# A change to a kernel

A Trainium2 kernel in raw Bass. Each change is traced through the code before it is run; then its result is given, and at the end why.

## The inputs

From the reference program:

~~~python
kernel_name = 'mk_xattn_ffn_d1_seqx_r8_f024b9'
~~~

The reference program's inputs, by name, type and shape:

~~~text
x: float32 [8, 256, 256]
ctx_512: float32 [8, 64, 64]
L0_xattn_Wq: float32 [256, 256]
L0_xattn_Wkv_expand: float32 [512, 64]
L0_xattn_Wout: float32 [256, 256]
L0_ffn_w1: float32 [1024, 256]
L0_ffn_g1: float32 [256]
L0_ffn_w2: float32 [1024, 256]
L0_ffn_g2: float32 [256]
L0_ffn_w3: float32 [256, 1024]
L0_ffn_g3: float32 [1024]
~~~

## The kernel

This version passes the check below. Parts that the changes do not touch are left out, as marked.

~~~python
import concourse.bass as bass
from concourse import mybir
from contextlib import ExitStack
fp32 = mybir.dt.float32
bf16 = mybir.dt.bfloat16
i16 = mybir.dt.int16
ALU = mybir.AluOpType
ACT = mybir.ActivationFunctionType
AX = mybir.AxisListType
P = 128
ROUND = 1.5 * 2.0 ** 23
INT_BIAS = 0x4080
MASKED = -3.0e38
def need(engine, semaphore, value):
    if isinstance(value, int) and value <= 0:
        return
    engine.wait_ge(semaphore, value)
def build_program(nc, x_d, ctx_d, wq_d, wkv_d, wout_d, w1_d, g1_d, w2_d, g2_d, w3_d, g3_d, out_d):
    B, S, D = x_d.shape
    SK, L = ctx_d.shape[1:]
    H = w1_d.shape[0]
    NH = 16
    HD = D // NH
    TB = S // P
    DC = D // P
    HC = H // P
    HPC = NH // DC
    PR = HPC // 2
    BD = TB * D
    NT = B * TB
    WN = H * D // P
    BLK = WN // P
    stack = ExitStack()
    with stack:
# ... lines 35 to 38 left out
        def sem(name):
            return stack.enter_context(nc.semaphore(name))
        x_sb = sb("x_sb", [P, NT * D])
        wq_in = sb("wq_in", [P, DC, D])
        wout_in = sb("wout_in", [P, DC, D])
# ... lines 44 to 47 left out
        g3b = sb("g3b", [P, H])
        ident = sb("ident", [P, P])
        ident_h = sb("ident_h", [P, P], bf16)
        ones = sb("ones", [P, P])
        mask_h = sb("mask_h", [P, HPC, SK], bf16)
        head_of = sb("head_of", [P, HPC])
        key_half = sb("key_half", [P, 2])
        wqT = sb("wqT", [P, DC, D])
        woutT = sb("woutT", [P, DC, D])
        wkvT = sb("wkvT", [L, 2 * D])
        ctxT = sb("ctxT", [L, B, 2, SK])
        kT = sb("kT", [P, DC, B * SK])
        v_all = sb("v_all", [P, B, D])
        k_diag = sb("k_diag", [P, DC, HPC, SK])
# ... lines 62 to 70 left out
        nrm = sb("nrm", [P, TB, D])
        nT = sb("nT", [P, DC, S])
        qT = sb("qT", [P, DC, S])
        row_max = sb("row_max", [P, TB, NH])
        probs = sb("probs", [P, TB, NH * SK])
        row_sum = sb("row_sum", [P, TB, NH])
        recip = sb("recip", [P, TB, NH])
        recip_w = sb("recip_w", [P, TB, D])
        probsT = sb("probsT", [P, 2 * PR, S])
        recipT = sb("recipT", [P, DC, S])
        attnT = sb("attnT", [P, DC, S])
        abs_sum = sb("abs_sum", [P, 3])
        w_s = sb("w_s", [P, 3])
        w_tmp = sb("w_tmp", [P, 8, 3])
        w_inv = sb("w_inv", [P, 3])
        w_ln = sb("w_ln", [P, 3])
        w_ath = sb("w_ath", [P, 3])
        w_tanh = sb("w_tanh", [P, WN])
        w_tern = sb("w_tern", [P, WN], bf16)
        wT = sb("wT", [P, 3 * WN], bf16)
        wide = bank("wide", 2048)
# ... lines 92 to 99 stand in the diff
            "wqT_done", "ctxT_done", "wkvT_done", "kT_done", "v_done", "woutT_done"))
        wqT_set, ctxT_set, wkvT_set, kT_set, v_set, woutT_set = map(sem, (
            "wqT_set", "ctxT_set", "wkvT_set", "kT_set", "v_set", "woutT_set"))
        bn_done, stats_done, ve_done, rstd_done, nb_done, n_ready = map(sem, (
            "bn_done", "stats_done", "ve_done", "rstd_done", "nb_done", "n_ready"))
        nT_done, nT_ready, q_done, qT_ready, kp_ready, vp_ready = map(sem, (
# ... lines 106 to 112 stand in the diff
        abs_done, wsum_done, ws_step, inv_ready, ln_in, ln_out, ath_ready = map(sem, (
            "abs_done", "wsum_done", "ws_step", "inv_ready", "ln_in", "ln_out", "ath_ready"))
        tanh_ready, tern_ready, wT_done, wT_ready = map(sem, (
            "tanh_ready", "tern_ready", "wT_done", "wT_ready"))
        def live(b):
            return not isinstance(b, int) or b < B
        u = sb("u", [P, TB, 2, D])
# ... lines 120 to 129 left out
        dq_x = sb("dq_x", [P, B * TB * 2])
        d2_x = sb("d2_x", [P, B * TB * 2])
        round_c = sb("round_c", [P, 2])
        q_x = sb("q_x", [P, TB, 2, D])
        xqT = sb("xqT", [P, TB, 2, DC, P], bf16)
        gate = sb("gate", [P, 2, H])
        hh = sb("hh", [P, 2, H])
        sq_junk = sb("sq_junk", [P, H], bf16)
        sum_sq = sb("sum_sq", [P, 2])
        c_h = sb("c_h", [P, 2, H])
# ... lines 140 to 145 left out
        qs_h = sb("qs_h", [P, 2])
        dq_h = sb("dq_h", [P, 2])
        q_h = sb("q_h", [P, 2, H])
        hT = sb("hT", [P, 2, HC, P], bf16)
        y = sb("y", [P, 2, D])
        b_bn, b_stats, u_ready, b_ve, b_a, u_max_ready = map(sem, (
            "b_bn", "b_stats", "u_ready", "b_ve", "b_a", "u_max_ready"))
        um_scaled, mx_ready, rmx_ready, qsx_ready, dqx_ready, d2x_ready = map(sem, (
            "um_scaled", "mx_ready", "rmx_ready", "qsx_ready", "dqx_ready", "d2x_ready"))
        qx_ready, xT_done, xqT_ready = map(sem, ("qx_ready", "xT_done", "xqT_ready"))
        up1_done, up2_done, gate_ready, hh_ready, sq_ready, c_ready, cm_ready = map(sem, (
            "up1_done", "up2_done", "gate_ready", "hh_ready", "sq_ready", "c_ready", "cm_ready"))
        ms_ready, r_ready, ah_ready, mh_ready, rmh_ready, qsh_ready, dqh_ready = map(sem, (
            "ms_ready", "r_ready", "ah_ready", "mh_ready", "rmh_ready", "qsh_ready", "dqh_ready"))
        qh_ready, hT_done, hT_ready, down_done, y_ready = map(sem, (
            "qh_ready", "hT_done", "hT_ready", "down_done", "y_ready"))
        stored = (sem("stored_even"), sem("stored_odd"))
        def low_half(ap):
            return ap.bitcast(bf16).rearrange("p (n two) -> p n two", two=2)[:, :, 0]
        def schedule(engine, slot):
            for T in range(1, 2 * TB):
                slot(T, T % TB, T // TB)
            with engine.Fori(2, B - 2) as j:
                for t in range(TB):
                    slot(TB * j + t, t, j)
            for T in range(NT - 2 * TB, NT + 2):
# ... lines 172 to 177 stand in the diff
            @block.sync
            def _(sp):
                def load_x(b0, n):
                    return sp.dma_start(
                        x_sb[:, b0 * BD:(b0 + n) * BD].rearrange("p (n d) -> p n d", d=D),
                        x_d[b0:b0 + n].rearrange("b (t p) d -> p (b t) d", p=P))
                load_x(0, 1).then_inc(x0_in, 16)
# ... lines 185 to 195 stand in the diff
                def store(T, t):
                    need(sp, y_ready, T + 1)
                    sp.dma_start(out_d.rearrange("b s d -> (b s) d")[bass.ds(T * P, P), :],
                                 y[:, t, :]).then_inc(stored[t], 16)
                with sp.Fori(0, B) as j:
                    for t in range(TB):
                        store(TB * j + t, t)
                for t in range(TB):
                    sp.wait_ge(stored[t], 16 * B)
            @block.gpsimd
            def _(pool):
# ... lines 207 to 209 left out
                g.memset(head_of[:], 1.0).then_inc(ones_set, 1)
# ... lines 211 to 216 left out
                g.memset(round_c[:, 0:1], ROUND + INT_BIAS)
                g.memset(round_c[:, 1:2], -float(INT_BIAS))
                g.memset(ones[:], 1.0).then_inc(const_set, 1)
# ... lines 220 to 222 left out
                g.affine_select(out=mask_h[:], in_=mask_h[:], compare_op=ALU.is_ge, fill=MASKED, base=0,
                                pattern=[[0, HPC], [-1, SK]], channel_multiplier=1).then_inc(const_set, 1)
                g.affine_select(out=head_of[:], in_=head_of[:], compare_op=ALU.is_ge, fill=0.0, base=0,
                                pattern=[[-HD, HPC]], channel_multiplier=1).then_inc(ones_set, 1)
                g.affine_select(out=key_half[:, 0:1], in_=key_half[:, 0:1], compare_op=ALU.is_ge, fill=0.0,
                                base=SK - 1, pattern=[[0, 1]], channel_multiplier=-1)
                g.affine_select(out=key_half[:, 1:2], in_=key_half[:, 1:2], compare_op=ALU.is_ge, fill=0.0,
                                base=-SK, pattern=[[0, 1]], channel_multiplier=1)
                pool.wait_ge(ones_set, 5)
                g.affine_select(out=head_of[:], in_=head_of[:], compare_op=ALU.is_ge, fill=0.0, base=HD - 1,
                                pattern=[[HD, HPC]], channel_multiplier=-1).then_inc(const_set, 1)
                def norm(b):
                    need(pool, stats_done, b + 1)
                    g.tensor_tensor(out=ln_ve[:], in0=ln_mv[:, :, 1], in1=ln_eps[:], op=ALU.add).then_inc(ve_done, 1)
                    need(pool, ve_done, b + 1)
                    need(pool, n_ready, b)
                    g.tensor_tensor(out=ln_rstd[:], in0=ln_ve[:], in1=neg_half[:], op=ALU.pow).then_inc(rstd_done, 1)
                    need(pool, rstd_done, b + 1)
                    g.tensor_tensor(out=ln_nb[:], in0=ln_mv[:, :, 0], in1=ln_rstd[:], op=ALU.mult).then_inc(nb_done, 1)
                    need(pool, nb_done, 2 * b + 1)
# ... lines 243 to 249 stand in the diff
                            in1=head_of[:].unsqueeze(2).to_broadcast([P, HPC, SK]), op=ALU.mult)
                    last.then_inc(kp_ready, 1)
                def values(b):
                    need(pool, pv_done, b)
                    v = v_all[:].rearrange("p b d -> p (b d)")[:, bass.ds(b * D, D)]
                    g.tensor_tensor(
                        out=v_pair[:], in0=v.rearrange("p (n h d) -> p n h d", h=2, d=HD),
                        in1=key_half[:].unsqueeze(1).unsqueeze(3).to_broadcast([P, 2 * PR, 2, HD]),
                        op=ALU.mult).then_inc(vp_ready, 1)
                pool.wait_ge(const_set, 3)
                norm(0)
                pool.wait_ge(kT_set, 2)
# ... lines 262 to 268 left out
                def iteration(j):
                    if live(j + 3):
                        norm(j + 3)
                    if live(j + 2):
                        keys(j + 2)
                    if live(j + 1):
                        values(j + 1)
                def factor(b):
                    need(pool, b_stats, b + 1)
                    g.tensor_tensor(out=fb_ve[:], in0=fb_mv[:, :, 1], in1=one_eps[:], op=ALU.mult).then_inc(b_ve, 1)
                    need(pool, b_ve, 2 * b + 1)
                    g.tensor_tensor(out=fb_ve[:], in0=fb_ve[:], in1=eps_eps[:], op=ALU.add).then_inc(b_ve, 1)
                    need(pool, b_ve, 2 * b + 2)
                    g.tensor_tensor(out=fb_a[:], in0=fb_ve[:], in1=neg_half[:], op=ALU.pow).then_inc(b_a, 1)
                def root(T, t):
# ... lines 284 to 287 left out
                    g.tensor_tensor(out=a_h[:, t:t + 1], in0=r_h[:, t:t + 1], in1=dq_x[:, bass.ds(2 * T + 1, 1)],
                                    op=ALU.mult).then_inc(ah_ready, 1)
                def gained(T, t):
                    need(pool, hh_ready, T + 1)
                    need(pool, qh_ready, T - 1)
# ... lines 293 to 299 stand in the diff
                iteration(0)
                with pool.Fori(1, 4) as j:
                    iteration(j)
                iteration(4)
                iteration(5)
                pool.wait_ge(g_ld, 48)
                factor(0)
                iteration(6)
# ... lines 308 to 311 left out
            def _(pe):
# ... lines 313 to 315 left out
                def square_T(bank_, w):
                    for kc in range(DC):
                        for oc in range(DC):
                            last = transpose(bank_[:, (kc * DC + oc) * P:(kc * DC + oc + 1) * P],
                                             w[:, oc, kc * P:(kc + 1) * P])
                    return last
                def values_of(b):
                    for n in range(2):
                        last = nc.tensor.matmul((bank4 if b % 4 == 0 else bank7)[:, n * D:(n + 1) * D], ctxT[:, b + n, :, :],
                                                wkvT[:, D:2 * D], start=True, stop=True)
                    last.then_inc(v_done, 1)
                def normT(b):
                    need(pe, n_ready, b + 1)
                    for kc in range(DC):
                        for t in range(TB):
                            last = transpose(bank6[:, kc * S + t * P:kc * S + (t + 1) * P],
                                             nrm[:, t, kc * P:(kc + 1) * P])
                    last.then_inc(nT_done, 1)
                def query(b):
                    need(pe, nT_ready, b + 1)
                    need(pe, rT_ready, b - 2)
                    for oc in range(DC):
                        for kc in range(DC):
                            last = nc.tensor.matmul(bank5[:, oc * S:(oc + 1) * S], wqT[:, kc, oc * P:(oc + 1) * P],
                                                    nT[:, kc, :], start=(kc == 0), stop=(kc == DC - 1))
                    last.then_inc(q_done, 1)
                def scores(b):
                    need(pe, shifted, 2 * b)
                    for c in range(DC):
                        nc.tensor.matmul(wide[:, c * 512:(c + 1) * 512], ident_h[:], mask_h[:],
# ... lines 346 to 351 stand in the diff
                            last = nc.tensor.matmul(wide[:, n * 512:(n + 1) * 512], qT[:, c, t * P:(t + 1) * P],
                                                    k_diag[:, c, :, :], start=(t == 1), stop=True)
                        last.then_inc(scores_done, 1)
                def probs_T(b, t):
                    need(pe, probs_ready, 2 * b + t + 1)
                    if t == 0 and live(b + 2):
# ... lines 358 to 365 left out
                def weigh(b):
# ... lines 367 to 369 left out
                    for c in range(DC):
# ... lines 371 to 397 left out
                pe.wait_ge(wq_ld, 16)
                square_T(bank7, wq_in).then_inc(wqT_done, 1)
                normT(0)
                pe.wait_ge(ctx_ld, 16)
# ... lines 402 to 404 left out
                pe.wait_ge(wkv_ld, 16)
                for n in range(2 * DC):
                    last = transpose(wide[0:L, n * P:(n + 1) * P], wkv_in[:, n, :])
# ... lines 408 to 412 left out
                for c in range(DC):
                    last = nc.tensor.matmul(wide[:, (2 + c) * 512:(3 + c) * 512], wkvT[:, c * P:(c + 1) * P],
# ... lines 415 to 418 left out
                pe.wait_ge(kT_set, 2)
                pe.wait_ge(cast_set, 1)
                pe.wait_ge(const_set, 3)
# ... lines 422 to 426 left out
                values_of(6)
                def iteration(j, i=None):
                    first = isinstance(j, int) and j == 0
# ... lines 430 to 441 stand in the diff
                    if i is not None:
# ... lines 443 to 460 stand in the diff
                iteration(5)
                def transposed(bank_, q, n):
                    return nc.tensor.matmul(bank_[:].bitcast(bf16)[:, n * P:(n + 1) * P], low_half(q), ident_h[:],
                                            is_transpose=True, start=True, stop=True)
                def tokens_T(b):
                    need(pe, xqT_ready, b)
                    for t in range(TB):
                        need(pe, qx_ready, 2 * b + t + 1)
                        for w in range(2):
# ... lines 470 to 489 stand in the diff
                    for n in range(HC):
                        last = transposed(bank5, q_h[:, t, n * P:(n + 1) * P], n)
                    last.then_inc(hT_done, 1)
                def down(T, t):
                    need(pe, hT_ready, T + 1)
                    need(pe, y_ready, T - 1)
                    w_cols = wT[:, 2 * WN:3 * WN].rearrange("p (o n k) -> p n o k", o=DC, k=P)
                    for n in range(HC):
                        last = nc.tensor.matmul(down_banks[t][:, 0:D], hT[:, t, n, :], w_cols[:, n, :, :],
# ... lines 499 to 512 stand in the diff
                probs_T(7, 1)
# ... lines 514 to 520 stand in the diff
                schedule(pe, slot)
            @block.scalar
            def _(act):
                a = nc.scalar
                def normalise(b):
                    need(act, nb_done, 2 * b + 2)
                    need(act, nT_done, b)
                    for t in range(TB):
                        last = a.activation(nrm[:, t, :], x_sb[:, tile_cols(b, t)], ACT.Identity,
                                            scale=ln_rstd[:, t:t + 1], bias=ln_nb[:, t:t + 1])
                    last.then_inc(n_ready, 1)
                def norm_T_copy(b):
                    need(act, nT_done, b + 1)
                    a.copy(nT[:].rearrange("p c s -> p (c s)"), bank6[:]).then_inc(nT_ready, 1)
                def query_copy(b):
                    need(act, q_done, b + 1)
                    need(act, scores_done, 2 * b)
                    a.copy(qT[:].rearrange("p c s -> p (c s)"), bank5[:]).then_inc(qT_ready, 1)
                def probs_T_copy(b, t):
                    for g in range(2):
                        need(act, pT_done, 4 * b + 2 * t + g + 1)
                        a.copy(probsT[:, g * PR:(g + 1) * PR, t * P:(t + 1) * P],
                               halves[g][:].rearrange("p (n s) -> p n s", s=P)).then_inc(pT_ready, 1)
                def recip_widen(b):
                    need(act, recip_ready, b + 1)
                    a.copy(recip_w[:].rearrange("p t (n d) -> p (t n) d", d=HD),
                           recip[:].rearrange("p t n -> p (t n)").unsqueeze(2).to_broadcast(
                               [P, TB * NH, HD])).then_inc(recip_wide, 1)
                def recip_T_copy(b):
                    need(act, rT_done, b + 1)
                    a.copy(recipT[:].rearrange("p c s -> p (c s)"), bank5[:]).then_inc(rT_ready, 1)
# ... lines 552 to 554 left out
                def abs_sums(i):
                    a.activation(wT[:, bass.ds(i * WN, WN)], w_in[:, bass.ds(i * WN, WN)], ACT.Abs,
                                 accum_out=abs_sum[:, bass.ds(i, 1)]).then_inc(abs_done, 1)
                def weight_tanh(i):
                    a.activation(w_tanh[:], w_in[:, bass.ds(i * WN, WN)], ACT.Tanh,
                                 scale=w_inv[:, bass.ds(i, 1)]).then_inc(tanh_ready, 1)
                act.dma_start(wq_in[:], wq_d.rearrange("(n p) l -> p n l", p=P)).then_inc(wq_ld, 16)
                normalise(0)
                norm_T_copy(0)
# ... lines 564 to 572 stand in the diff
                    a.copy(v_all[:, n:n + 2, :].rearrange("p b d -> p (b d)"), bank_[:]).then_inc(v_set, 1)
                exponentials(0, 0)
                exponentials(0, 1)
                normalise(2)
                def iteration(j, meanwhile=None):
                    if not isinstance(j, int) or j:
                        recip_T_copy(j - 1)
                    if live(j + 2):
                        norm_T_copy(j + 2)
                    if meanwhile is not None:
# ... lines 583 to 588 stand in the diff
                    if live(j + 2):
                        query_copy(j + 2)
# ... lines 591 to 604 stand in the diff
                iteration(4)
                act.wait_ge(ln_in, 1)
                a.activation(w_ln[:], w_ln[:], ACT.Ln).then_inc(ln_out, 1)
                iteration(5)
                act.wait_ge(const_set, 3)
                def quantise(T, t):
                    need(act, qsh_ready, T + 1)
                    need(act, hT_done, T - 1)
                    a.activation(q_h[:, t, :], c_h[:, t, :], ACT.Identity, scale=qs_h[:, t:t + 1],
                                 bias=round_c[:, 0:1]).then_inc(qh_ready, 1)
                def tokens_T_copy(b):
                    need(act, xT_done, b + 1)
                    need(act, up2_done, 2 * b)
                    a.activation(xqT[:].rearrange("p t w c k -> p (t w c k)"), bank6[:].bitcast(i16), ACT.Identity,
                                 bias=round_c[:, 1:2]).then_inc(xqT_ready, 1)
                def silu(T, t, b):
                    need(act, up1_done, T + 1)
                    need(act, dqx_ready, b + 1)
                    a.activation(gate[:, t, :], wide[:, 0:H], ACT.Silu,
                                 scale=dq_x[:, bass.ds(2 * T, 1)]).then_inc(gate_ready, 1)
                def square(T, t):
                    need(act, hh_ready, T + 1)
                    a.activation(sq_junk[:], hh[:, t, :], ACT.Square,
                                 accum_out=sum_sq[:, t:t + 1]).then_inc(sq_ready, 1)
                def hidden_T_copy(T, t):
                    need(act, hT_done, T + 1)
                    a.activation(hT[:, t, :, :].rearrange("p n k -> p (n k)"), bank5[:].bitcast(i16), ACT.Identity,
                                 bias=round_c[:, 1:2]).then_inc(hT_ready, 1)
                def slot(T, t, b):
                    if live_tile(T - 2):
# ... lines 635 to 646 stand in the diff
                probs_T_copy(6, 1)
                exponentials(7, 0)
                recip_T_copy(6)
                exponentials(7, 1)
                probs_T_copy(7, 0)
                probs_T_copy(7, 1)
                tokens_T_copy(0)
# ... lines 654 to 659 left out
            def _(dve):
                v = nc.vector
                def measure(b):
                    need(dve, stats_done, b)
                    need(dve, nb_done, 2 * b)
                    for t in range(TB):
                        v.bn_stats(ln_bn[:, t, :], x_sb[:, tile_cols(b, t)]).then_inc(bn_done, 1)
                    need(dve, bn_done, 2 * b + 2)
# ... lines 668 to 683 left out
                def sums(b, between=None):
                    for t in range(TB):
# ... lines 686 to 688 left out
                        v.tensor_reduce(out=row_sum[:, t, :], in_=probs[:, t, :].rearrange("p (n k) -> p n k", k=SK),
                                        op=ALU.add, axis=AX.X).then_inc(sums_ready, 1)
                    need(dve, sums_ready, 2 * b + 2)
                    v.reciprocal(recip[:], row_sum[:]).then_inc(recip_ready, 1)
                def divide(b):
                    need(dve, pv_done, b + 1)
                    need(dve, rT_ready, b + 1)
                    v.tensor_tensor(attnT[:].rearrange("p c s -> p (c s)"), bank4[:],
                                    recipT[:].rearrange("p c s -> p (c s)"), ALU.mult).then_inc(attnT_ready, 1)
                def residual(b):
                    need(dve, wo_done, b + 1)
                    cols = bass.ds(b * BD, BD)
                    v.tensor_tensor(x_sb[:, cols], bank4[:], x_sb[:, cols], ALU.add).then_inc(bank4_free, 1)
                def ternary(i):
                    need(dve, tanh_ready, i + 1)
                    v.tensor_scalar(w_tern[:], w_tanh[:], ROUND, ROUND, ALU.add, ALU.subtract).then_inc(tern_ready, 1)
                def weights_T_copy(i):
                    need(dve, wT_done, i + 1)
                    v.tensor_copy(wT[:, bass.ds(i * WN, WN)], wide[:].bitcast(bf16)[:, 0:WN]).then_inc(wT_ready, 1)
                dve.wait_ge(ident_set, 1)
                v.tensor_copy(ident_h[:], ident[:]).then_inc(cast_set, 1)
                dve.wait_ge(x0_in, 16)
# ... lines 711 to 713 left out
                v.tensor_scalar(wqT[:].rearrange("p c s -> p (c s)"), bank7[:], float(HD) ** -0.5, None,
                                ALU.mult).then_inc(wqT_set, 1)
                dve.wait_ge(ctxT_done, 1)
                v.tensor_copy(ctxT[:], bank4[0:L, :].rearrange("p (b k) -> p b k", k=SK).unsqueeze(2).to_broadcast(
                    [L, B, 2, SK])).then_inc(ctxT_set, 1)
                dve.wait_ge(wkvT_done, 1)
# ... lines 720 to 725 stand in the diff
                                  (bank4 if b % 4 == 0 else bank7)[:]).then_inc(v_set, 1)
# ... lines 727 to 733 stand in the diff
                maximum(0, 1)
# ... lines 735 to 742 stand in the diff
                        divide(j - 1)
                    sums(j)
                    if i is not None:
                        ternary(i)
                    if meanwhile is not None:
                        meanwhile()
                    if live(j + 3):
                        measure(j + 3)
                    if live(j + 1):
                        maximum(j + 1, 0)
                    if live(j + 3):
                        aggregate(j + 3)
                    if live(j + 1):
                        maximum(j + 1, 1)
                    if not first:
                        residual(j - 1)
                    if live(j + 1):
                        shift(j + 1, 0)
                        shift(j + 1, 1)
# ... lines 762 to 777 stand in the diff
                step(v.tensor_tensor(sq, w_s[:], w_s[:], ALU.mult))
                step(v.tensor_scalar(poly, sq, 1.0 / 13, None, ALU.mult))
                for n in (11, 9, 7, 5, 3):
                    step(v.scalar_tensor_tensor(out=poly, in0=poly, scalar=1.0 / n, in1=sq, op0=ALU.add, op1=ALU.mult))
                step(v.scalar_tensor_tensor(out=poly, in0=poly, scalar=1.0, in1=w_s[:], op0=ALU.add, op1=ALU.mult))
                step(v.tensor_scalar(one_minus, w_s[:], -1.0, 1.0, ALU.mult, ALU.add))
                step(v.reciprocal(one_minus, one_minus))
                step(v.tensor_scalar(small, w_s[:], 0.25, None, ALU.is_lt))
                v.scalar_tensor_tensor(out=w_ln[:], in0=w_s[:], scalar=1.0, in1=one_minus, op0=ALU.add,
                                       op1=ALU.mult).then_inc(ln_in, 1)
# ... lines 788 to 791 left out
                def aggregate_sum(b):
                    for t in range(TB):
                        last = v.bn_aggr(fb_mv[:, t, :], fb_bn[:, t, :])
                    last.then_inc(b_stats, 1)
# ... lines 796 to 806 left out
                def scales_1(b):
                    need(dve, b_a, b + 1)
                    need(dve, u_max_ready, b + 1)
                    v.tensor_tensor(m_x[:], u_max[:], fb_a[:].unsqueeze(2).to_broadcast([P, TB, 2]),
                                    ALU.mult).then_inc(um_scaled, 1)
# ... lines 812 to 814 left out
                def scales_3(b):
                    need(dve, mx_ready, b + 1)
                    v.reciprocal(rm_x[:], m_x[:]).then_inc(rmx_ready, 1)
                    v.tensor_tensor(dq_x[:, bass.ds(b * 2 * TB, 2 * TB)].rearrange("p (t w) -> p t w", w=2), m_x[:],
                                    w_ath[:, 0:2].unsqueeze(1).to_broadcast([P, TB, 2]),
                                    ALU.mult).then_inc(dqx_ready, 1)
                def scales_4(b):
                    cols = bass.ds(b * 2 * TB, 2 * TB)
                    need(dve, rmx_ready, b + 1)
                    v.scalar_tensor_tensor(out=qs_x[:], in0=rm_x[:], scalar=127.0,
                                           in1=fb_a[:].unsqueeze(2).to_broadcast([P, TB, 2]), op0=ALU.mult,
                                           op1=ALU.mult).then_inc(qsx_ready, 1)
                    need(dve, dqx_ready, b + 1)
                    v.scalar_tensor_tensor(out=d2_x[:, cols], in0=dq_x[:, cols], scalar=1.0 / H, in1=dq_x[:, cols],
                                           op0=ALU.mult, op1=ALU.mult).then_inc(d2x_ready, 1)
                def quantise(b):
                    need(dve, qsx_ready, b + 1)
                    need(dve, xT_done, b)
                    for t in range(TB):
                        for w in range(2):
                            last = v.tensor_scalar(q_x[:, t, w, :], u[:, t, w, :], qs_x[:, t, w:w + 1],
                                                   ROUND + INT_BIAS, ALU.mult, ALU.add)
                        last.then_inc(qx_ready, 1)
                def gated(T, t):
# ... lines 839 to 844 stand in the diff
                                    ALU.mult, ALU.add).then_inc(ms_ready, 1)
                def hidden_max(T, t):
                    need(dve, c_ready, T + 1)
                    v.tensor_reduce(out=c_max[:, t:t + 1], in_=c_h[:, t, :], op=ALU.max, axis=AX.X,
                                    apply_absolute_value=True).then_inc(cm_ready, 1)
                def hidden_clip(T, t):
                    one = slice(t, t + 1)
                    need(dve, cm_ready, T + 1)
                    need(dve, ah_ready, T + 1)
                    v.tensor_scalar(m_h[:, one], c_max[:, one], a_h[:, one], 1e-4, ALU.mult, ALU.max).then_inc(mh_ready, 1)
                def hidden_recip(T, t):
                    one = slice(t, t + 1)
                    need(dve, mh_ready, T + 1)
                    v.reciprocal(rm_h[:, one], m_h[:, one]).then_inc(rmh_ready, 1)
                    v.tensor_scalar(dq_h[:, one], m_h[:, one], w_ath[:, 2:3], None, ALU.mult).then_inc(dqh_ready, 1)
                def hidden_scale(T, t):
                    one = slice(t, t + 1)
                    need(dve, rmh_ready, T + 1)
                    v.tensor_scalar(qs_h[:, one], rm_h[:, one], a_h[:, one], 127.0, ALU.mult, ALU.mult).then_inc(qsh_ready, 1)
                def finish(T, t, b):
# ... lines 865 to 867 left out
                    v.scalar_tensor_tensor(out=y[:, t, :], in0=down_banks[t][:, 0:D], scalar=dq_h[:, t:t + 1],
                                           in1=x_sb[:, bass.ds(T * D, D)], op0=ALU.mult,
                                           op1=ALU.add).then_inc(y_ready, 1)
                def slot(T, t, b):
                    front = t == 0 and live(b + 1)
                    if live_tile(T):
                        gated(T, t)
                    if live_tile(T - 1):
                        hidden_clip(T - 1, 1 - t)
                    if front:
# ... lines 878 to 890 stand in the diff
                        centre(b + 2)
                    if live_tile(T):
                        mean_square(T, t)
                    if front:
# ... lines 895 to 903 stand in the diff
                    scales_1(b)
                    scales_2(b)
                    scales_3(b)
                    scales_4(b)
                    quantise(b)
                def log_branch():
                    dve.wait_ge(ln_out, 1)
                    step(v.tensor_scalar(log, w_ln[:], 0.5, None, ALU.mult))
                    step(v.tensor_tensor(diff, poly, log, ALU.subtract))
                    step(v.tensor_tensor(diff, diff, small, ALU.mult))
                    step(v.tensor_tensor(w_ath[:], log, diff, ALU.add))
                    v.tensor_scalar(w_ath[:], w_ath[:], 1.0 / 127, None, ALU.mult).then_inc(ath_ready, 1)
                iteration(5, meanwhile=log_branch)
                dve.wait_ge(g_ld, 48)
                measure_sum(0)
                aggregate_sum(0)
                centre(0)
                dve.wait_ge(ath_ready, 1)
                iteration(6)
# ... lines 923 to 949 left out
~~~

## The check

Each version is built for the chip and then run in the instruction-level simulator with its race detector on. The run must end, and the outputs must be finite and agree with the reference within bounds. A version can fail by a data race, a semaphore race, a deadlock, NaN or inf, wrong values, a read of memory that it has not written, or a refusal by the build. The simulator fills memory that was never written with NaN and refuses most reads of bytes that still belong to an earlier tile.

## Change 1, to the kernel above

~~~diff
--- before.py
+++ after.py
@@ -92,8 +92,9 @@
         bank4, bank5, bank6, bank7 = bank("bank4"), bank("bank5"), bank("bank6"), bank("bank7")
         halves = (bank6, bank7)
         down_banks = (bank4, bank7)
-        x0_in, x_in, wq_ld, ctx_ld, wkv_ld, wout_ld, w_ld, g_ld = map(sem, (
-            "x0_in", "x_in", "wq_ld", "ctx_ld", "wkv_ld", "wout_ld", "w_ld", "g_ld"))
+        x0_in, x12_in, x_in, wq_ld, ctx_ld, wkv_ld, wout_ld, g_ld = map(sem, (
+            "x0_in", "x12_in", "x_in", "wq_ld", "ctx_ld", "wkv_ld", "wout_ld", "g_ld"))
+        w_ld = [sem(f"w{i}_ld") for i in (1, 2, 3)]
         ones_set, const_set, ident_set, cast_set = map(sem, (
             "ones_set", "const_set", "ident_set", "cast_set"))
         wqT_done, ctxT_done, wkvT_done, kT_done, v_done, woutT_done = map(sem, (
@@ -106,7 +107,7 @@
             "nT_done", "nT_ready", "q_done", "qT_ready", "kp_ready", "vp_ready"))
         scores_done, max_ready, shifted, probs_ready, sums_ready, recip_ready = map(sem, (
             "scores_done", "max_ready", "shifted", "probs_ready", "sums_ready", "recip_ready"))
-        recip_wide = sem("recip_wide")
+        recip_wide, kp0_ready = sem("recip_wide"), sem("kp0_ready")
         pT_done, pT_ready, pv_done, rT_done, rT_ready, attnT_ready = map(sem, (
             "pT_done", "pT_ready", "pv_done", "rT_done", "rT_ready", "attnT_ready"))
         wo_done, bank4_free = sem("wo_done"), sem("bank4_free")
@@ -172,6 +173,8 @@
                 slot(T, T % TB, T // TB)
         def live_tile(T):
             return not isinstance(T, int) or 0 <= T < NT
+        def last_tile(T):
+            return isinstance(T, int) and T == NT - 1
         def tile_cols(b, t, n=D):
             return bass.ds(b * BD + t * D, n)
         with nc.Block() as block:
@@ -185,11 +188,12 @@
                 sp.dma_start(ctx_in[:], ctx_d.rearrange("b s l -> (b s) l").rearrange(
                     "(n p) l -> p n l", p=P)).then_inc(ctx_ld, 16)
                 sp.dma_start(wkv_in[:], wkv_d.rearrange("(n p) l -> p n l", p=P)).then_inc(wkv_ld, 16)
-                load_x(1, B - 1).then_inc(x_in, 16)
-                sp.dma_start(wout_in[:], wout_d.rearrange("(n p) l -> p n l", p=P)).then_inc(wout_ld, 16)
+                load_x(1, 2).then_inc(x12_in, 16)
                 for i, w in enumerate((w1_d, w2_d, w3_d)):
                     sp.dma_start(w_in[:, i * WN:(i + 1) * WN].rearrange("p (n c) -> p n c", c=w.shape[1]),
-                                 w.rearrange("(n p) c -> p n c", p=P)).then_inc(w_ld, 16)
+                                 w.rearrange("(n p) c -> p n c", p=P)).then_inc(w_ld[i], 16)
+                load_x(3, B - 3).then_inc(x_in, 16)
+                sp.dma_start(wout_in[:], wout_d.rearrange("(n p) l -> p n l", p=P)).then_inc(wout_ld, 16)
                 sp.dma_start(g12[:, 0, :], g1_d.partition_broadcast(P)).then_inc(g_ld, 16)
                 sp.dma_start(g12[:, 1, :], g2_d.partition_broadcast(P)).then_inc(g_ld, 16)
                 sp.dma_start(g3b[:], g3_d.partition_broadcast(P)).then_inc(g_ld, 16)
@@ -243,7 +247,7 @@
                     g.tensor_tensor(out=ln_nb[:], in0=ln_nb[:], in1=neg_one[:], op=ALU.mult).then_inc(nb_done, 1)
                 def keys(b):
                     need(pool, scores_done, 2 * b)
-                    for c in range(DC):
+                    for c in range(1 if isinstance(b, int) and b == 0 else DC):
                         last = g.tensor_tensor(
                             out=k_diag[:, c, :, :],
                             in0=kT[:, c, bass.ds(b * SK, SK)].unsqueeze(1).to_broadcast([P, HPC, SK]),
@@ -293,7 +297,8 @@
                     g.tensor_tensor(out=c_h[:, t, :], in0=hh[:, t, :], in1=g3b[:], op=ALU.mult).then_inc(c_ready, 1)
                 def slot(T, t, b):
                     if live_tile(T):
-                        gained(T, t)
+                        if not last_tile(T):
+                            gained(T, t)
                         root(T, t)
                     if t == 1 and live(b + 2):
                         factor(b + 2)
@@ -346,6 +351,8 @@
                                          start=True, stop=False)
                     need(pe, qT_ready, b + 1)
                     need(pe, kp_ready, b + 1)
+                    if isinstance(b, int) and b == 0:
+                        pe.wait_ge(kp0_ready, 1)
                     for t in range(TB):
                         for c in range(DC):
                             n = t * DC + c
@@ -430,12 +437,18 @@
                     if live(j + 1):
                         scores(j + 1)
                     if first:
+                        pe.wait_ge(inv_ready, 1)
                         normT(2)
                         pe.wait_ge(v_set, 4)
                     probs_T(j, 0)
-                    if not first:
+                    if first:
+                        pe.wait_ge(wout_ld, 16)
+                        square_T(bank5, wout_in).then_inc(woutT_done, 1)
+                    else:
                         project(j - 1)
                     probs_T(j, 1)
+                    if first:
+                        pe.wait_ge(woutT_set, 1)
                     if live(j + 2):
                         query(j + 2)
                     weigh(j)
@@ -443,18 +456,13 @@
                         need(pe, shifted, 2 * j + 4)
                         weights_T(i)
                     recip_T(j)
-                    if first:
-                        pe.wait_ge(wout_ld, 16)
-                        square_T(bank6, wout_in).then_inc(woutT_done, 1)
-                        pe.wait_ge(woutT_set, 1)
                     if live(j + 3):
                         normT(j + 3)
                     if i is not None:
                         need(pe, wT_ready, i + 1)
+                pe.wait_ge(abs_done, 3)
+                nc.tensor.matmul(bank6[:, 0:3], ones[:], abs_sum[:], start=True, stop=True).then_inc(wsum_done, 1)
                 iteration(0)
-                pe.wait_ge(abs_done, 3)
-                nc.tensor.matmul(bank7[:, 0:3], ones[:], abs_sum[:], start=True, stop=True).then_inc(wsum_done, 1)
-                pe.wait_ge(inv_ready, 1)
                 with pe.Fori(1, 4) as j:
                     iteration(j, j - 1)
                 iteration(4)
@@ -470,20 +478,19 @@
                             for c in range(DC):
                                 last = transposed(bank6, q_x[:, t, w, c * P:(c + 1) * P], (t * 2 + w) * DC + c)
                     last.then_inc(xT_done, 1)
-                def up(T, t, b):
-                    for w, done in ((0, up1_done), (1, up2_done)):
-                        if w == 0:
-                            need(pe, xqT_ready, b + 1)
-                            need(pe, gate_ready, T)
-                        else:
-                            need(pe, hh_ready, T)
-                        w_cols = wT[:, w * WN:(w + 1) * WN].rearrange("p (n c k) -> p n c k", c=DC, k=P)
-                        for n in range(H // 512):
-                            for c in range(DC):
-                                last = nc.tensor.matmul(wide[:, (w * 2 + n) * 512:(w * 2 + n + 1) * 512],
-                                                        xqT[:, t, w, c, :], w_cols[:, 4 * n:4 * n + 4, c, :],
-                                                        start=(c == 0), stop=(c == DC - 1))
-                        last.then_inc(done, 1)
+                def up(T, t, b, w):
+                    if w == 0:
+                        need(pe, xqT_ready, b + 1)
+                        need(pe, gate_ready, T)
+                    else:
+                        need(pe, hh_ready, T)
+                    w_cols = wT[:, w * WN:(w + 1) * WN].rearrange("p (n c k) -> p n c k", c=DC, k=P)
+                    for n in range(H // 512):
+                        for c in range(DC):
+                            last = nc.tensor.matmul(wide[:, (w * 2 + n) * 512:(w * 2 + n + 1) * 512],
+                                                    xqT[:, t, w, c, :], w_cols[:, 4 * n:4 * n + 4, c, :],
+                                                    start=(c == 0), stop=(c == DC - 1))
+                    last.then_inc((up1_done, up2_done)[w], 1)
                 def hidden_T(T, t):
                     need(pe, qh_ready, T + 1)
                     need(pe, hT_ready, T)
@@ -499,14 +506,16 @@
                                                 start=(n == 0), stop=(n == HC - 1))
                     last.then_inc(down_done, 1)
                 def slot(T, t, b):
-                    if t == 1 and live(b + 1):
-                        tokens_T(b + 1)
+                    if live_tile(T + 1):
+                        up(T + 1, 1 - t, b + t, 0)
                     if live_tile(T - 2):
                         down(T - 2, t)
                     if live_tile(T + 1):
-                        up(T + 1, 1 - t, b + t)
+                        up(T + 1, 1 - t, b + t, 1)
                     if live_tile(T - 1):
                         hidden_T(T - 1, 1 - t)
+                    if t == 0 and live(b + 1):
+                        tokens_T(b + 1)
                 iteration(6)
                 probs_T(7, 0)
                 project(6)
@@ -514,7 +523,8 @@
                 weigh(7)
                 tokens_T(0)
                 recip_T(7)
-                up(0, 0, 0)
+                up(0, 0, 0, 0)
+                up(0, 0, 0, 1)
                 project(7)
                 slot(0, 0, 0)
                 need(pe, bank4_free, B + 1)
@@ -564,9 +574,12 @@
                 query_copy(0)
                 act.wait_ge(kT_done, 1)
                 a.copy(kT[:, 1, :], wide[:, 1536:2048]).then_inc(kT_set, 1)
-                act.wait_ge(x_in, 16)
-                normalise(1)
-                norm_T_copy(1)
+                for i in range(3):
+                    if i == 2:
+                        normalise(1)
+                        norm_T_copy(1)
+                    act.wait_ge(w_ld[i], 16)
+                    abs_sums(i)
                 query_copy(1)
                 for n, bank_ in ((4, bank4), (6, bank7)):
                     act.wait_ge(v_done, n // 2 + 1)
@@ -583,6 +596,9 @@
                         meanwhile()
                     recip_widen(j)
                     probs_T_copy(j, 0)
+                    if isinstance(j, int) and j == 0:
+                        act.wait_ge(woutT_done, 1)
+                        a.copy(woutT[:].rearrange("p c s -> p (c s)"), bank5[:]).then_inc(woutT_set, 1)
                     probs_T_copy(j, 1)
                     if live(j + 3):
                         normalise(j + 3)
@@ -591,14 +607,7 @@
                     if live(j + 1):
                         exponentials(j + 1, 0)
                         exponentials(j + 1, 1)
-                def first_abs_sums():
-                    act.wait_ge(w_ld, 48)
-                    abs_sums(0)
-                iteration(0, first_abs_sums)
-                abs_sums(1)
-                abs_sums(2)
-                act.wait_ge(woutT_done, 1)
-                a.copy(woutT[:].rearrange("p c s -> p (c s)"), bank6[:]).then_inc(woutT_set, 1)
+                iteration(0)
                 act.wait_ge(inv_ready, 1)
                 with act.Fori(1, 4) as j:
                     iteration(j, lambda: weight_tanh(j - 1))
@@ -635,12 +644,12 @@
                         hidden_T_copy(T - 2, t)
                     if live_tile(T):
                         square(T, t)
-                    if t == 1 and live(b + 1):
-                        tokens_T_copy(b + 1)
                     if live_tile(T + 1):
                         silu(T + 1, 1 - t, b + t)
-                    if live_tile(T - 1):
+                    if live_tile(T - 1) and not last_tile(T - 1):
                         quantise(T - 1, 1 - t)
+                    if t == 0 and live(b + 1):
+                        tokens_T_copy(b + 1)
                 recip_T_copy(5)
                 recip_widen(6)
                 probs_T_copy(6, 0)
@@ -720,6 +729,10 @@
                 v.tensor_copy(wkvT[:], wide[0:L, 0:512]).then_inc(wkvT_set, 1)
                 dve.wait_ge(kT_done, 1)
                 v.tensor_copy(kT[:, 0, :], wide[:, 1024:1536]).then_inc(kT_set, 1)
+                dve.wait_ge(const_set, 3)
+                dve.wait_ge(kT_set, 2)
+                v.tensor_tensor(k_diag[:, 1, :, :], kT[:, 1, 0:SK].unsqueeze(1).to_broadcast([P, HPC, SK]),
+                                head_of[:].unsqueeze(2).to_broadcast([P, HPC, SK]), ALU.mult).then_inc(kp0_ready, 1)
                 def values_copy(b, n):
                     dve.wait_ge(v_done, n)
                     v.tensor_copy(v_all[:, b:b + 2, :].rearrange("p b d -> p (b d)"),
@@ -727,7 +740,7 @@
                 values_copy(0, 1)
                 values_copy(2, 2)
                 v.memset(w_tmp[:], 0.0).then_inc(bank4_free, 1)
-                dve.wait_ge(x_in, 16)
+                dve.wait_ge(x12_in, 16)
                 measure(1)
                 aggregate(1)
                 maximum(0, 0)
@@ -735,8 +748,18 @@
                 shift(0, 0)
                 shift(0, 1)
                 measure(2)
-                dve.wait_ge(bn_done, 6)
+                dve.wait_ge(wsum_done, 1)
+                steps = [0]
+                def step(instruction):
+                    steps[0] += 1
+                    instruction.then_inc(ws_step, 1)
+                    dve.wait_ge(ws_step, steps[0])
+                sq, poly, one_minus, log, diff, small = (w_tmp[:, n, :] for n in range(6))
+                step(v.tensor_scalar(w_s[:], bank6[:, 0:3], 1.0 / (H * D), None, ALU.mult))
                 aggregate(2)
+                step(v.tensor_scalar(w_inv[:], w_s[:], 1e-8, None, ALU.add))
+                v.reciprocal(w_inv[:], w_inv[:]).then_inc(inv_ready, 1)
+                dve.wait_ge(x_in, 16)
                 def iteration(j, i=None, meanwhile=None):
                     first = isinstance(j, int) and j == 0
                     if not first:
@@ -762,16 +785,6 @@
                     if i is not None:
                         weights_T_copy(i)
                 iteration(0)
-                dve.wait_ge(wsum_done, 1)
-                steps = [0]
-                def step(instruction):
-                    steps[0] += 1
-                    instruction.then_inc(ws_step, 1)
-                    dve.wait_ge(ws_step, steps[0])
-                sq, poly, one_minus, log, diff, small = (w_tmp[:, n, :] for n in range(6))
-                step(v.tensor_scalar(w_s[:], bank7[:, 0:3], 1.0 / (H * D), None, ALU.mult))
-                step(v.tensor_scalar(w_inv[:], w_s[:], 1e-8, None, ALU.add))
-                v.reciprocal(w_inv[:], w_inv[:]).then_inc(inv_ready, 1)
                 with dve.Fori(1, 4) as j:
                     iteration(j, j - 1)
                 iteration(4)
@@ -839,6 +852,14 @@
                     need(dve, gate_ready, T + 1)
                     need(dve, up2_done, T + 1)
                     v.tensor_tensor(hh[:, t, :], gate[:, t, :], wide[:, H:2 * H], ALU.mult).then_inc(hh_ready, 1)
+                def gained(T, t):
+                    need(dve, hh_ready, T + 1)
+                    need(dve, qh_ready, T - 1)
+                    v.tensor_tensor(c_h[:, t, :], hh[:, t, :], g3b[:], ALU.mult).then_inc(c_ready, 1)
+                def quantise_hidden(T, t):
+                    need(dve, qsh_ready, T + 1)
+                    v.tensor_scalar(q_h[:, t, :], c_h[:, t, :], qs_h[:, t:t + 1], ROUND + INT_BIAS, ALU.mult,
+                                    ALU.add).then_inc(qh_ready, 1)
                 def mean_square(T, t):
                     need(dve, sq_ready, T + 1)
                     v.tensor_scalar(ms_h[:, t:t + 1], sum_sq[:, t:t + 1], d2_x[:, bass.ds(2 * T + 1, 1)], 1e-8,
@@ -878,13 +899,18 @@
                         token_max(b + 1)
                     if t == 1 and live(b + 2):
                         measure_sum(b + 2)
-                        aggregate_sum(b + 2)
                     if live_tile(T - 1):
                         hidden_recip(T - 1, 1 - t)
+                    if t == 1 and live(b + 2):
+                        aggregate_sum(b + 2)
                     if front:
                         scales_1(b + 1)
+                    if last_tile(T):
+                        gained(T, t)
                     if live_tile(T - 1):
                         hidden_scale(T - 1, 1 - t)
+                        if last_tile(T - 1):
+                            quantise_hidden(T - 1, 1 - t)
                     if front:
                         scales_2(b + 1)
                     if t == 1 and live(b + 2):
@@ -895,9 +921,11 @@
                         scales_3(b + 1)
                         scales_4(b + 1)
                         quantise(b + 1)
+                    if last_tile(T):
+                        hidden_max(T, t)
                     if live_tile(T - 2):
                         finish(T - 2, t, b - 1)
-                    if live_tile(T):
+                    if live_tile(T) and not last_tile(T):
                         hidden_max(T, t)
                 def front_end(b):
                     token_max(b)
~~~

### Trace

**Step 1. Hunks in order.**
- Semaphores: `x12_in`, list `w_ld[3]`, `kp0_ready` added; `last_tile` added.
- SP: x is loaded as batches 1-2 (`x12_in`), weights, then batches 3-7 (`x_in`), then wout.
- Pool: `keys(0)` writes only `k_diag[:, 0]`; `gained(15)` is skipped.
- PE: `scores(0)` waits `kp0_ready`. The weight-sum matmul moves from bank7 to bank6, before `iteration(0)`. The wout transpose moves from bank6 to bank5. `up` is split by `w`, and `tokens_T` moves to t == 0.
- ACT: abs sums come earlier, the wout copy reads bank5, `tokens_T_copy` moves to t == 0, and `quantise(15)` is skipped.
- DVE: `k_diag[:, 1]`, early `w_s`/`w_inv`, `gained(15)`, `quantise_hidden(15)`; aggregates and `hidden_max` are reordered.

**Step 2. Sizes.** bank6 holds `DC * S` = 512 floats with S = TB*128, and the `xqT` layout matches DC = 2, TB = 2. The wide score slices give `HPC * SK` = 512, so HPC = 8, SK = 64. The indices `2 * b + t + 1`, `(0, 1)` parities and `values_of(6)` fit B = 8, NT = 16.

**Step 3. Is x ready where the ACT wait on `x_in` was removed?** `normalise(1)` waits `nb_done` 4, which Pool raises after `stats_done` 2, which DVE raises after `x12_in`. Batch 2 is in the same DMA. `measure(3)` sits in `iteration(0)`, after `dve.wait_ge(x_in, 16)`. Each weight has its own semaphore at 16, so no partial DMA count mixes in.

**Step 4. k_diag split.** DVE waits `const_set` 3 and `kT_set` 2, then writes [128, 8, 64] from two SBUF inputs. PE needs both `kp_ready` 1 and `kp0_ready` 1. Pool's later write in `keys(1)` needs `scores_done` 2, which follows the PE wait, so both the read and the rewrite are ordered. `kT_set` 2 requires ACT's copy after `query_copy(0)`, which needs nothing that DVE issues later.

**Step 5. bank6 weight sum.** `abs_done` 3 follows `norm_T_copy(1)` on ACT's strict FIFO, so is the old bank6 content consumed? The call `query_copy(1)` shows that a query(1) precedes `iteration(0)`; it needs `nT_ready` 2. Its place is in the left-out PE lines. DVE reads bank6 in the first `step`, waits `ws_step`, and later raises `inv_ready`; PE waits that before `normT(2)` overwrites bank6.
Cycle? ACT's third abs sum needs `nb_done` 4, fed by DVE's `aggregate(1)`, issued before DVE waits `wsum_done`. `aggregate(2)` then feeds norm(2) and `normalise(2)`, neither of which is upstream of `abs_done`. No cycle appears.

**Step 6. Removed `dve.wait_ge(bn_done, 6)`.** `measure` itself ends with `need(dve, bn_done, 2 * b + 2)`, equal to 6 for b = 2. The removed wait was redundant.

**Step 7. wout through bank5.** The previous occupant is query(1). `scores(1)` at the head of `iteration(0)` waits `qT_ready` 2, so the copy out has finished. ACT copies between `probs_T_copy(0, 0)` and `(0, 1)`; PE issues the transpose between the matching probs_T calls and waits `woutT_set` before `query(2)` writes bank5. `project(0)` comes later, in `iteration(1)`.

**Step 8. Steady slots, T = 2b.** PE: `up(2b+1, w=0)` needs `gate_ready` 2b+1, from ACT slot 2b-1. `up(.., w=1)` needs `hh_ready` 2b+1, from DVE's `gated(2b)`. Then comes `tokens_T(b+1)`. ACT's `tokens_T_copy(b+1)` waits `up2_done` 2b+2, exactly tile 2b+1, already issued. In slot 2b+1, `up(2b+2, 0)` waits `xqT_ready` b+2, raised at ACT's slot 2b. Overwriting `gate[:, t]` by silu(T) follows `up1_done` T+1; PE had passed `hh_ready` T-1 in `up(T-1, 1)`, so gated(T-2) is done. The first slot, a middle one and the last dead ones all advance.

**Step 9. `c_ready`, now raised by two engines.** Pool gives 15 increments, DVE the 16th. DVE's `hidden_max(14)` in slot 14 waits `c_ready` 15 before DVE issues `gained(15)` in slot 15. So the DVE increment always follows all of Pool's. Its overwrite of `c_h[:, 1]` waits `qh_ready` 14, tile 13's quantise. `g3b` is covered by DVE's `g_ld` 48.

**Step 10. `q_h[:, 1]` for tile 15.** `quantise_hidden` lacks ACT's `need(act, hT_done, T - 1)`. Tile 13's transpose must be past. DVE's `finish(13)` in slot 15 consumes down(13), which PE issues after hidden_T(13). The wait itself lies in left-out lines 865-867, but the passing code must wait there for its down bank. The data overwrite is ordered.

**Step 11. `qh_ready`, also raised by two engines.** ACT raises it for tiles 0..14 (values 1..15), DVE once for tile 15. PE's `hidden_T(14)` waits `qh_ready` 15. Can DVE's increment arrive while ACT has given only 14?
- ACT slot 15 is: `hidden_T_copy(13)`, `square(15)`, `quantise(14)`.
- DVE slot 15 waits `qh_ready` 14 (`gained(15)`), issues `hidden_scale(14)`, waits `sq_ready` 16, then runs `hidden_max(15)` and `finish(13)`.
- DVE slot 16 waits `cm_ready` 16, `ah_ready` 16, `mh_ready`, `rmh_ready` and `qsh_ready` 16, then issues `quantise_hidden(15)`. `finish(14)`, the first item needing down(14) and hence tile 14's transpose, comes afterwards.
- `sq_ready` 16 is raised by `square(15)`, which stands before `quantise(14)` on ACT, so it does not prove that quantise(14) finished.
- `ah_ready` 16 comes from Pool's root(15). Its printed part reads `r_h` and `dq_x`; lines 284-287 are hidden, but its natural chain is `ms_ready`, fed by the same `sq_ready`.
- `finish(13)` needs only down(13), which PE issues before `hidden_T(14)`.

No printed line orders ACT's 15th increment before DVE's. With ACT at 14, DVE's increment makes 15 and releases `hidden_T(14)` while `q_h[:, 0]` is still tile 12's or half written. In normal timing ACT's short quantise probably wins, so the numbers may come out right, yet the wait can be met by either increment.

**Step 12. Remaining.** The quantise operands (fp32, pointer scalar plus immediate) mirror the token `quantise`. The split `v_set` increments are unchanged.

**Step 13. Weighing.** The early hunks and slot reordering close. `c_ready` is protected by `hidden_max(14)`; `qh_ready` has no such guard, because `finish(14)` comes after the new increment. The forecast is a report of a semaphore race on `qh_ready` near the tail. The remaining doubt is the hidden root lines and how strictly the detector treats two incrementing engines.

Verdict before the run: it fails with a semaphore race (chance of passing: 30 in 100).

### Result

The version failed with a semaphore race.

~~~text
SemaphoreRace: DVE (I-2304) increments semaphore 195:qh_ready from 15 to 16 and is not ordered after PE (I-1197)'s wait for it >= 15, which can be met by Activation (I-1606) (incremented it to 15) and also by this update: on hardware the wait may pass after either.
~~~

## Trying a fix

Step 11 found this: DVE I-2304 is `quantise_hidden(15)`, PE I-1197's wait for 15 belongs to `hidden_T(14)`, and Activation I-1606 is `quantise(14)`. The repair must put DVE's increment to 16 after Activation's to 15; a wait for `T` does so.

~~~diff
--- before.py
+++ after.py
@@ -858,4 +858,5 @@
                     v.tensor_tensor(c_h[:, t, :], hh[:, t, :], g3b[:], ALU.mult).then_inc(c_ready, 1)
                 def quantise_hidden(T, t):
+                    need(dve, qh_ready, T)
                     need(dve, qsh_ready, T + 1)
                     v.tensor_scalar(q_h[:, t, :], c_h[:, t, :], qs_h[:, t:t + 1], ROUND + INT_BIAS, ALU.mult,
~~~

With T = 15, DVE waits for 15 before it raises `qh_ready`, so its increment follows all those that PE's wait counts. No cycle appears: `quantise(14)` needs `qsh_ready` 15 from DVE slot 15 and `hT_done` 13, neither of which depends on slot 16. `c_ready` is guarded by `hidden_max(14)`. The overwrite of `q_h[:, 1]` rests on the likely wait in `finish(13)`; a later hidden fault is the main risk, and a modest one. Chance of passing: 88 in 100.

The patched version passed the check.

The run confirms that the added wait removes the report and brings no deadlock; the patched version was not run on a chip. The patch is a cure: both engines still raise `qh_ready`, now in a fixed order. It gives up any overlap of DVE's tile 15 quantise with ACT's `quantise(14)`. The wait could not stand in `gained(15)`, which precedes the `hidden_scale(14)` that ACT needs. The try said that the repair must put DVE's increment after Activation's. That is too strict, since a semaphore of its own for DVE's tile 15 quantise, on which `hidden_T(15)` waits, would also do. It also said that the overwrite of `q_h[:, 1]` rests on a likely wait in `finish(13)`. With the patch it needs no left-out line: ACT's `hidden_T_copy(13)` waits for `hT_done` 14, which PE raises when tile 13 is transposed, and stands before the `quantise(14)` whose increment DVE now waits for.

## Why change 1 failed

The rule is that an increment which a wait does not count, but by which the wait can also be met, must be ordered after that wait or after the increments it counts. It comes from the message and the passing run. Before the change ACT alone raised `qh_ready`, in FIFO order. The Trainium skill's overview calls the engines unsynchronized, so a chip could transpose `q_h[:, 0]` too early: a possible harm, not run on a chip.

The trace in hindsight. The forecast was right, and step 11 decided it. Step 9 rightly cleared `c_ready`, since `hidden_max(14)` waits for 15 on DVE before `gained(15)` is issued. Step 5 (place of query(1)), step 10 (the wait inside `finish`) and step 11 (`ah_ready` and the hidden lines of `root`) rested partly on left-out lines. The result settles the step 11 doubt about `root`: no hidden line orders the pair. On step 13's doubt, the two runs together show that the detector accepts two incrementing engines when they are ordered: the patched version keeps both on `qh_ready` and passes.

To carry over. When part of some work moves to another engine but keeps its counting semaphore, take each wait that does not count the new engine's increment, and check that this increment comes after the wait, or after the increments which the wait counts; compare `c_ready`, which had such an order, with `qh_ready`, which did not.
